# A change to a kernel

A Trainium2 kernel in raw Bass. Each change is traced through the code before it is run; then its result is given, and at the end why.

## The inputs

From the reference program:

~~~python
kernel_name = 'mk_perceiver_d2_seqx_r2_0c2e60'
~~~

The reference program's inputs, by name, type and shape:

~~~text
x: float32 [4, 128, 512]
ctx_1024: float32 [4, 2048, 512]
L0_xattn_Wq: float32 [512, 512]
L0_xattn_bq: float32 [512]
L0_xattn_Wk: float32 [512, 512]
L0_xattn_bk: float32 [512]
L0_xattn_Wv: float32 [512, 512]
L0_xattn_bv: float32 [512]
L0_xattn_Wo: float32 [512, 512]
L0_xattn_bo: float32 [512]
L0_attn_W_in: float32 [2320, 512]
L0_attn_conv_w: float32 [1280, 4]
L0_attn_conv_b: float32 [1280]
L0_attn_dt_bias: float32 [16]
L0_attn_A_log: float32 [16]
L0_attn_D_param: float32 [16]
L0_attn_norm_w: float32 [1024]
L0_attn_W_out: float32 [512, 1024]
L0_ffn_gate_w: float32 [8, 512]
L0_ffn_gate_b: float32 [8]
L0_ffn_expert_bias: float32 [8]
L0_ffn_w1: float32 [8, 512, 2048]
L0_ffn_b1: float32 [8, 2048]
L0_ffn_w2: float32 [8, 2048, 512]
L0_ffn_b2: float32 [8, 512]
L1_xattn_w_q: float32 [512, 512]
L1_xattn_b_q: float32 [512]
L1_xattn_w_kv: float32 [512, 1024]
L1_xattn_b_kv: float32 [1024]
L1_xattn_w_out: float32 [512, 512]
L1_xattn_b_out: float32 [512]
L1_attn_Wq: float32 [512, 512]
L1_attn_bq: float32 [512]
L1_attn_Wk: float32 [512, 512]
L1_attn_bk: float32 [512]
L1_attn_Wv: float32 [512, 512]
L1_attn_bv: float32 [512]
L1_attn_Wo: float32 [512, 512]
L1_attn_bo: float32 [512]
L1_ffn_gate_w: float32 [8, 512]
L1_ffn_w_gate: float32 [8, 256, 512]
L1_ffn_w_up: float32 [8, 256, 512]
L1_ffn_w_down: float32 [8, 512, 256]
~~~

## The kernel

This version passes the check below. Parts that the changes do not touch are left out, as marked.

~~~python
from contextlib import ExitStack
import math
import concourse.bass as bass
from concourse import mybir
F32 = mybir.dt.float32
ALU = mybir.AluOpType
ACT = mybir.ActivationFunctionType
AX = mybir.AxisListType
P = 128
B = 4
T = B * P
D = 512
KD = D // P
Z = 2048
ZB = 512
NZB = Z // ZB
# ... lines 17 to 25 left out
E = 8
# ... lines 27 to 29 left out
MORE = (T - 1) // P
TILES = E + MORE
# ... lines 32 to 53 left out
        self.ready, self.read = sems[0], dict(zip(("act", "dve", "exp"), sems[1:]))
        self.number, self.reader, self.count, self.at, self.before = {}, {}, {}, {}, {}
# ... lines 56 to 77 left out
def build(nc, a, out):
    ctx = ExitStack()
    with ctx:
# ... lines 81 to 102 left out
        csum_blk = sb("csum_blk", [P, B * NZB, KD])
# ... lines 104 to 117 left out
        ctx_raw = overlay("ctx_raw", 36 * KB, [P, NZB, KD, ZB])
        ctx_hi = overlay("ctx_hi", 4 * KB, [P, NZB, KD, ZB], F32R)
        ctx_lo = overlay("ctx_lo", 36 * KB, [P, NZB, KD, ZB], F32R)
# ... lines 121 to 187 left out
        tokens_at = [nc.dram_tensor(f"tokens_at{n}", ((TILES + 1) * P, D), F32, kind="Internal").ap() for n in range(2)]
# ... lines 189 to 221 left out
        ctx_loaded = [sem(f"ctx_loaded{j}") for j in range(NZB)]
# ... lines 223 to 230 left out
        k_moved = [sem(f"k_moved{j}") for j in range(NZB)]
# ... lines 232 to 357 left out
        PROLOGUE = NZB + ZC // 2
# ... lines 359 to 363 left out
        def kv_bank(tile):
            return tile % 8 if isinstance(tile, int) and tile < PROLOGUE else 7
        block = ctx.enter_context(nc.Block())
        @block.sync
        def _(sp):
            def wait_in_loop(semaphore, value):
                sp.wait_ge(semaphore, value)
                sp.sem_inc(sp_waited, 1)
            for b in range(B):
                sp.dma_start(X[:, b], a["x"][b]).then_inc(x_loaded[b], 16)
            sp.dma_start(wq0[:], a["wq0"]).then_inc(w0_loaded, 16)
            sp.dma_start(cols[:], a["cols"]).then_inc(consts_loaded, 16)
            sp.dma_start(bv0[:], a["bv0"]).then_inc(consts_loaded, 16)
            sp.dma_start(w_raw[:], a["w_kv0"]).then_inc(w_loaded, 16)
            for j in range(NZB):
                sp.dma_start(ctx_raw[:, j], a["ctxT"][0, j]).then_inc(ctx_loaded[j], 16)
            def move_k(k, g, j):
                wait_in_loop(k_read, k + 1)
                for r in range(4):
                    sp.dma_start(K_rows[g % 2][j * DK:(j + 1) * DK, r], K_tile[j % 2][r * DK:(r + 1) * DK])\
                      .then_inc(k_moved[j], 16)
            for j in range(NZB):
                move_k(j, 0, j)
            for i in range(2):
                move_k(NZB + i, 1, i)
            sp.wait_ge(zeros_made, 1)
# ... lines 390 to 396 stand in the diff
                        j = i - 8
                        wait_in_loop(kv_tile, b * 2 * H + (PROLOGUE + tiles_before(i) + 1))
                        sp.dma_start(ctx_raw[:, j], a["ctxT"][bass.ds(b + 1, 1), j].rearrange("o p k z -> (o p) k z"))\
                          .then_inc(ctx_loaded[j], 16)
            for i in range(2, H - G):
                move_k((B - 1) * H + NZB + i, i // 4 + 1, i % 4)
            sp.wait_ge(kv_tile, PROLOGUE + 2 * H * B - 12)
            for j in range(NZB):
                sp.wait_ge(k_moved[j], 64 * B * G)
            sp.dma_start(wo0, a["wo0"]).then_inc(wo0_loaded, 16)
            for dst, src in ((w_xbc, "w_xbc"), (w_zdt, "w_zdt"), (w_out, "w_out")):
                sp.dma_start(dst, a[src]).then_inc(wB_loaded, 16)
            sp.wait_ge(o_written, B * G + 2)
            sp.dma_start(rows[:], a["rows"]).then_inc(rows_loaded, 16)
            def quarter_loads(e, q):
                sp.dma_start(w1q[q], a["w1"][bass.ds(e, 1), q].rearrange("o p f -> (o p) f"))\
                  .then_inc(w1_loaded[q], 16)
                sp.dma_start(w2q[q], a["w2"][bass.ds(e, 1), q].rearrange("o p k f -> (o p) k f"))\
                  .then_inc(w2_loaded[q], 16)
            sp.wait_ge(gated_ready, B)
            for q in range(4):
                quarter_loads(0, q)
            sp.wait_ge(tiles2.read["dve"], tiles2.count[("mo", B - 1)])
            sp.dma_start(b2, a["b2"]).then_inc(b2_loaded, 16)
            for dst, src in ((ctx_head, "ctx_head"), (wqA, "wqA"), (wkA, "wkA"), (wvA, "wvA"), (woA, "woA")):
                sp.dma_start(dst, a[src]).then_inc(wD_loaded, 16)
            def token_rows(l, t):
                wait_in_loop(gathered[l], t)
                src = tokens_at[l].rearrange("(t p) d -> t p d", p=P)
                src = src[t] if isinstance(t, int) else src[bass.ds(t, 1)].rearrange("o p d -> (o p) d")
                sp.dma_start(rows_in, src).then_inc(rows_in_loaded[l], 16)
            def tile_loads(t, e):
                token_rows(0, t)
                for q in range(4):
                    wait_in_loop(h_written, t * 4 + q + 1)
                    wait_in_loop(quarter_done, t * 4 + q + 1)
# ... lines 433 to 442 stand in the diff
            for dst, src in ((wqB, "wqB"), (wkB, "wkB"), (wvB, "wvB"), (woB, "woB")):
                sp.dma_start(dst, a[src]).then_inc(wE_loaded, 16)
            sp.wait_ge(tiles3.ready, tiles3.number[("o3", B - 1)] + 1)
            def small_loads(n, e):
                for dst, src in ((wg[n], "wg"), (wu[n], "wu"), (wd[n], "wd")):
                    sp.dma_start(dst, a[src][bass.ds(e, 1)].rearrange("o p k f -> (o p) k f"))\
                      .then_inc(wF_loaded[n], 16)
            for n in range(2):
                sp.wait_ge(down_done, n + 1)
                small_loads(n, n)
# ... lines 453 to 459 stand in the diff
                    small_loads(n, i * 2 + n)
            sp.wait_ge(experts_known[1], 1)
            for t in range(E, TILES):
                token_rows(1, t)
                sp.wait_ge(down_done, t + 1)
                small_loads(t % 2, sp.value_load(expert_int[0:1, t - E:t - E + 1], min_val=0, max_val=E - 1))
            token_rows(1, TILES)
            for b in range(B):
                sp.wait_ge(out_copied[b % 2], b // 2 + 1)
                sp.dma_start(out[b], X[:, b]).then_inc(stored, 16)
            sp.wait_ge(stored, B * 16)
        @block.gpsimd
        def _(pool):
            def scatter_tokens(l):
                pool.wait_ge(zeros_stored, 2 * (TILES + 1) * 16)
                pool.wait_ge(slot_known[l], 1)
                for b in range(B):
                    pool.indirect_dma_start(tokens_at[l], bass.IndirectOffsetOnAxis(ap=slot_int[:, b:b + 1], axis=0),
                                            xn[:, b], None).then_inc(scattered[l], 16)
            def near_diagonal(m, start, keep, fill, pattern, channel, made, count):
                pool.memset(m, start).then_inc(made, 1)
                pool.wait_ge(made, count)
# ... lines 482 to 495 left out
            def queries(n, batch, g, splits):
                if not (isinstance(n, int) and n < 2):
                    pool.wait_ge(scores_ready, n * 8 - 8)
                pool.wait_ge(ctx_split, splits)
                for r in range(4):
                    d = slice(r * DK, (r + 1) * DK)
                    own = xn[d, batch, g * P:(g + 1) * P] if isinstance(batch, int) else \
                        xn[d, bass.ds(batch, 1), g * P:(g + 1) * P].rearrange("p o t -> p (o t)")
                    for j in range(NZB):
                        ins = pool.tensor_copy(q_rows[g % 2][j * DK:(j + 1) * DK, r], own)
                    ins.then_inc(q_copied, 1)
                    pool.wait_ge(q_copied, n * 4 + (r + 1))
                pool.sem_inc(q_ready, 1)
            def split_context(m, n):
                j, k = n // 2, slice(n % 2 * 2, n % 2 * 2 + 2)
                pool.wait_ge(ctx_hi_made, m + 1)
                pool.wait_ge(ctx_summed, m + 1)
                pool.tensor_tensor(ctx_lo[:, j, k], ctx_raw[:, j, k], ctx_hi[:, j, k].bitcast(F32), ALU.subtract)\
                    .then_inc(ctx_split, 1)
            for n in range(2 * NZB):
                split_context(n, n)
            for m in range(G):
                tiles1.wait_read(pool, ("q0", m))
            queries(0, 0, 0, 2 * NZB)
            queries(1, 0, 1, 2 * NZB)
# ... lines 521 to 527 stand in the diff
                    for n in range(half * NZB, (half + 1) * NZB):
                        split_context(b * 2 * NZB + (2 * NZB + n), n)
                    queries(b * G + (G + half), b + 1, half, b * 2 * NZB + (2 * NZB + (half + 1) * NZB))
            queries((B - 1) * G + 2, B - 1, 2, B * 2 * NZB)
            queries((B - 1) * G + 3, B - 1, 3, B * 2 * NZB)
            pool.wait_ge(o_written, B * G + 2)
            near_diagonal(upper[:], 1.0, ALU.is_ge, 0.0, [[1, P]], -1, masks_made, 1)
            near_diagonal(later[:], 1.0, ALU.is_gt, 0.0, [[-1, P]], 1, masks_made, 3)
            near_diagonal(causal[:], 0.0, ALU.is_gt, -MASK, [[0, 4], [-1, P]], 1, masks_made, 5)
            pool.memset(ones[:], 1.0).then_inc(masks_made, 1)
            pool.iota(count[:], [[1, P]], base=0, channel_multiplier=0, allow_small_or_imprecise_dtypes=True)\
                .then_inc(masks_made, 1)
            pool.iota(own[:], [[0, 8]], base=0, channel_multiplier=1, allow_small_or_imprecise_dtypes=True)\
                .then_inc(masks_made, 1)
            pool.wait_ge(tiles2.ready, tiles2.number[("o0", B - 1)] + 1)
            pool.memset(pre.rearrange("p m (b t) -> p m b t", b=B)[:, :, :, 0:TAPS - 1], 0.0)\
                .then_inc(pad_zero, 1)
            pool.wait_ge(rows_loaded, 16)
            for b in range(B):
                tiles2.wait_read(pool, ("xt", b, 1))
                pool.tensor_tensor(xD[:, b], xtok[:, b], row("d_param"), ALU.mult).then_inc(xD_ready, 1)
            tiles2.wait_ready(pool, ("gt", B - 1))
            pool.wait_ge(masks_made, 9)
# ... lines 551 to 563 left out
        def _(act):
# ... lines 565 to 572 left out
            def turn_read(tiles, st, dst):
                for b in range(B):
                    turn_read_one(tiles, st, dst, b)
            def turn_read_one(tiles, st, dst, b):
                tiles.wait_ready(act, (st, "turn", b))
                act.activation(dst[:, :, b * P:(b + 1) * P],
# ... lines 579 to 586 left out
            def k_tile(n, tile, g, j):
# ... lines 588 to 590 left out
                elif not (isinstance(n, int) and n == 0):
# ... lines 592 to 609 left out
            def context_rounded(batch, n):
                j, k = n // 2, slice(n % 2 * 2, n % 2 * 2 + 2)
                act.wait_ge(ctx_loaded[j], batch * 16 + 16)
                act.activation(ctx_hi[:, j, k], ctx_raw[:, j, k], ACT.Copy)\
                   .then_inc(ctx_hi_made, 1)
            def head(s, i, tile, b=None, before=True, partial=True, scores=True, project=True, more_context=True):
                if partial:
                    partial_output(s - 2)
                if before:
                    probs_read(s - 1, 0)
                if project:
                    k_tile(b * G + (i // 4 + 1), tile, (i // 4 + 1) % G, i % 4)
                if more_context and 10 <= i <= 13:
                    context_rounded(b + 1, 2 * (i - 10) + 1)
                if before:
                    probs_read(s - 1, 2)
                if scores:
                    exps(s, i)
                if more_context and 9 <= i <= 12:
                    context_rounded(b + 1, 2 * (i - 9))
            for n in range(2 * NZB):
                context_rounded(0, n)
            for j in range(NZB):
# ... lines 633 to 639 stand in the diff
                head((B - 1) * H + i, i, (B - 1) * 2 * H + PROLOGUE + tiles_before(i), B - 1, before=i <= H, scores=i < H,
                     project=i < H - G, more_context=False)
            turn_read(tiles2, "a0", xnT)
            std(1)
            turn_read(tiles2, "n1", xnT)
            act.wait_ge(pad_zero, 1)
            preb = pre.rearrange("p m (b t) -> p m b t", b=B)
            def conv_sigmoid(m):
                act.wait_ge(conv_acc, m + 1)
                if m >= 4:
                    act.wait_ge(conv_ready, m - 3)
                act.activation(sig[:, m % 4], conv[:, m], ACT.Sigmoid).then_inc(conv_sig, 1)
            for m in range(CB):
                tiles2.wait_ready(act, ("xbc", m))
                act.activation(preb[:, m, :, TAPS - 1:], ps[:, tiles2.bank(("xbc", m))].rearrange("p (b t) -> p b t", b=B),
                               ACT.Copy).then_inc(tiles2.read["act"], 1)
                if m >= 2:
                    conv_sigmoid(m - 2)
            conv_sigmoid(CB - 2)
            conv_sigmoid(CB - 1)
            act.wait_ge(dt_in, 1)
            act.activation(dts[:, 2], dts[:, 1], ACT.Exp, scale=-1.0).then_inc(dt_step_act, 1)
            act.wait_ge(dt_in, 2)
# ... lines 663 to 676 left out
            for n, (b, q) in enumerate(SEG):
                tiles2.wait_ready(act, ("seg", b, q))
                if n >= 4:
                    tiles2.wait_ready(act, ("y", b - 1, 1))
                act.activation(decay[:, n % 4], ps[:, tiles2.bank(("seg", b, q))], ACT.Exp)\
                   .then_inc(tiles2.read["act"], 1)
            for b in range(B):
                act.wait_ge(gated_ready, b + 1)
                step(act.activation(sqj, gated[:, b], ACT.Square, accum_out=small[:, 4, b:b + 1]))
            act.sem_inc(sq_ready, 1)
            act.wait_ge(dt_in, 3)
            act.activation(small[:, 6], small[:, 5], ACT.Sqrt).then_inc(sq_ready, 1)
            for b in range(B):
                for f in range(2):
                    tiles2.wait_ready(act, ("gturn", b, f))
                    act.activation(gT[:, 4 * f:4 * f + 4, b * P:(b + 1) * P],
                                   ps[:, tiles2.bank(("gturn", b, f))].rearrange("p (k t) -> p k t", k=4),
                                   ACT.Copy).then_inc(tiles2.read["act"], 1)
            std(2)
            turn_read(tiles2, "n2", xnT)
            tiles2.wait_ready(act, "oneT")
            act.activation(onehotT, ps[0:E, tiles2.bank("oneT")], ACT.Copy).then_inc(tiles2.read["act"], 1)
            def tile_tokens(l, t):
# ... lines 700 to 706 stand in the diff
                    for m in range(4):
                        ins = act.activation(hT[q % 2][:, m], ps[:, q % 2, m * P:(m + 1) * P], ACT.Relu,
                                             bias=w1q[q][:, KD * FQ + m:KD * FQ + m + 1])
                    ins.then_inc(h_written, 1)
                tile_tokens(0, t + 1)
            act.wait_ge(combined[0], TILES + 1)
            for b in range(B):
                act.activation(X[:, b], ps[:, 4 + b], ACT.Copy).then_inc(x_copied, 1)
            def small_attention(st, norm, kbias, wait_w):
                std(norm)
                turn_read(tiles3, "n" + st, xnT)
                for m in range(G):
                    tiles3.wait_ready(act, ("k" + st, m))
                    act.activation(kT[:, m], ps[:, tiles3.bank(("k" + st, m))], ACT.Identity,
                                   bias=col(kbias, m)).then_inc(tiles3.read["act"], 1)
                base = 0 if st == "3" else B * G
                def exps(b, r):
                    n = b * 4 + r
                    act.wait_ge(sm_max, base + n + 1)
                    if b >= 2:
                        tiles3.wait_ready(act, ("t" + st, b - 2, r))
                    for g in range(G):
# ... lines 729 to 758 left out
                        for r in following:
                            exps(b + 1, r)
                        turned_read(b, 0)
                        turned_read(b, 2)
                    else:
                        turned_read(b, 0)
                        for r in following[:1]:
                            exps(b + 1, r)
                        turned_read(b, 2)
                        for r in following[1:]:
                            exps(b + 1, r)
                values_read(B - 1)
            row0v = small[:, 4:8]
            small_attention("3", 3, "bk1", 9)
            small_attention("4", 4, "bk2", 9)
            std(5)
            turn_read(tiles3, "n5", xnT)
            act.wait_ge(choice_ready, 1)
            act.activation(topv[:, 1], topv[:, 0], ACT.Sigmoid).then_inc(choice_ready, 1)
            def gate(t):
                act.wait_ge(gu_tile, t * 2 + 1)
                act.wait_ge(hu_ready, t + 1)
                act.activation(sgF, ps[:, 0, 0:IB * P].rearrange("p (m s) -> p m s", m=IB), ACT.Sigmoid)\
# ... lines 782 to 788 stand in the diff
            act.wait_ge(combined[1], TILES + 1)
            for b in range(0, B, 2):
                act.activation(X[:, b], ps[:, 4 + b], ACT.Copy).then_inc(out_copied[0], 1)
        @block.vector
        def _(dve):
            steps = [0]
            def step(ins):
                steps[0] += 1
                ins.then_inc(dve_step, 1)
                dve.wait_ge(dve_step, steps[0])
            def last_step(ins):
                steps[0] += 1
                ins.then_inc(dve_step, 1)
            def rsqrt(v, r, t):
                step(dve.reciprocal(r, r))
                step(dve.tensor_tensor(t, v, r, ALU.mult))
                step(dve.tensor_tensor(t, t, r, ALU.mult))
                step(dve.tensor_scalar(t, t, -0.5, 1.5, ALU.mult, ALU.add))
                step(dve.tensor_tensor(r, r, t, ALU.mult))
            def layernorm(n, with_stats=True):
                if with_stats:
                    for b in range(B):
                        if n == 0:
# ... lines 812 to 822 left out
                for b in range(B):
                    dve.tensor_scalar(xn[:, b], X[:, b], mv[:, b, 0:1], small[:, 1, b:b + 1],
                                      ALU.subtract, ALU.mult).then_inc(xn_ready[n], 1)
            def add_output(tiles, st, bias=None):
                if bias is not None:
                    for b in range(B):
                        ins = dve.tensor_tensor(X[:, b], X[:, b], row(bias), ALU.add)
                    step(ins)
                for b in range(B):
                    tiles.wait_ready(dve, (st, b))
                    ins = dve.tensor_tensor(X[:, b], ps[:, tiles.bank((st, b))], X[:, b], ALU.add)
                    ins.then_inc(tiles.read["dve"], 1)
                    if b >= 1:
                        tiles.wait_read(dve, (st, b - 1))
                        dve.bn_stats(stats[:, b - 1], X[:, b - 1])
                tiles.wait_read(dve, (st, B - 1))
                step(dve.bn_stats(stats[:, B - 1], X[:, B - 1]))
            dve.wait_ge(consts_made, 8)
            layernorm(0)
            for n in range(2):
                dve.wait_ge(w_hi_made, n + 1)
                dve.tensor_tensor(w_lo[:, n], w_raw[:, n], w_hi[:, n].bitcast(F32), ALU.subtract).then_inc(w_split, 1)
            dve.wait_ge(consts_loaded, 32)
            def context_sum(batch, n):
                j, k = n // 2, slice(n % 2 * 2, n % 2 * 2 + 2)
                dve.wait_ge(ctx_loaded[j], batch * 16 + 16)
                dst = csum_blk[:, j, k] if isinstance(batch, int) else \
                    csum_blk[:, bass.ds(batch * NZB + j, 1), k].rearrange("p o k -> p (o k)")
                dve.tensor_reduce(dst, ctx_raw[:, j, k], AX.X, ALU.add).then_inc(ctx_summed, 1)
            for n in range(NZB):
                context_sum(0, n)
            for m in range(G):
                if m == G // 2:
                    for n in range(NZB, 2 * NZB):
                        context_sum(0, n)
                tiles1.wait_ready(dve, ("q0", m))
                dve.tensor_scalar(xn[:, :, m * P:(m + 1) * P],
                                  ps[:, tiles1.bank(("q0", m))].rearrange("p (b t) -> p b t", b=B), col("bq0", m), QSCALE,
                                  ALU.add, ALU.mult).then_inc(tiles1.read["dve"], 1)
            tiles1.wait_read(dve, ("q0", G - 1))
            def v_tile(tile, v, pair):
                dve.wait_ge(kv_tile, tile + 1)
                dve.tensor_tensor(V[pair][:, 2 * v:2 * v + 2], ps[:, kv_bank(tile)].rearrange("p (c d) -> p c d", c=2),
                                  bv0[:, pair * 2 * P:(pair + 1) * 2 * P].unsqueeze(1).to_broadcast([P, 2, 2 * P]),
                                  ALU.add).then_inc(v_read, 1)
            def maxima(s, i):
                for c in range(2):
                    dve.wait_ge(scores_ready, 2 * s + c + 1)
                    ins = dve.tensor_reduce(negmax[:, i % 2, 1 + c:2 + c], ps[:, 2 * c:2 * c + 2], AX.XY, ALU.max)
                ins.then_inc(max_part, 1)
                dve.wait_ge(max_part, s + 1)
                dve.tensor_scalar(negmax[:, i % 2, 0:1], negmax[:, i % 2, 1:2], negmax[:, i % 2, 2:3], -1.0,
                                  ALU.max, ALU.mult).then_inc(max_ready, 1)
# ... lines 876 to 886 left out
            def group_output(n, g, batch):
                dve.wait_ge(folded, n * 4 + 4)
                dst = xn[:, batch, g * P:(g + 1) * P] if isinstance(batch, int) else \
                    xn[:, bass.ds(batch, 1), g * P:(g + 1) * P].rearrange("p o t -> p (o t)")
                dve.tensor_tensor(dst.rearrange("p (h d) -> p h d", h=4),
                                  ps[:, 6, g % 2 * P:(g % 2 + 1) * P].rearrange("p (h d) -> p h d", h=4),
                                  osum[:, 2].unsqueeze(2).to_broadcast([P, 4, DK]), ALU.mult).then_inc(o_written, 1)
            def head(s, i, tile, b=None, before=True, partial=True, scores=True, project=True, values=True,
                     more_context=True):
                if scores:
                    maxima(s, i)
                if partial and i % 4 == 1:
                    group_output(b * G + (i // 4 - 1), i // 4 - 1, b)
                if before:
                    probs_read(s - 1, 1)
                if more_context and 10 <= i <= 13:
                    context_sum(b + 1, 2 * (i - 10) + 1)
                if before:
                    probs_read(s - 1, 3)
                if more_context and 9 <= i <= 12:
                    context_sum(b + 1, 2 * (i - 9))
                if before and i % 4 == 0:
                    row_factors(b * G + (i // 4 - 1), i // 4 - 1)
                if values:
                    for k, v in enumerate(value_tiles(i)[0]):
                        v_tile(tile + (1 + k if project else k), v, value_tiles(i)[1])
            for j in range(NZB):
                v_tile(3 * j + 1, 2 * j, 0)
# ... lines 915 to 921 stand in the diff
                head((B - 1) * H + i, i, (B - 1) * 2 * H + PROLOGUE + tiles_before(i), B - 1, before=i <= H,
                     scores=i < H, project=i < H - G, values=i < 8, more_context=False)
            dve.wait_ge(rows_loaded, 16)
            dve.wait_ge(masks_made, 9)
            add_output(tiles2, "o0", "bo0")
            layernorm(1, with_stats=False)
            preb = pre.rearrange("p m (b t) -> p m b t", b=B)
            def silu(m):
                dve.wait_ge(conv_sig, m + 1)
                dve.tensor_tensor(conv[:, m], conv[:, m], sig[:, m % 4], ALU.mult).then_inc(conv_ready, 1)
            for m in range(CB):
                cm = conv[:, m].rearrange("p (b t) -> p b t", b=B)
                tiles2.wait_read(dve, ("xbc", m))
                step(dve.tensor_scalar(cm, preb[:, m, :, 0:P], col("conv_w", m * TAPS), col("conv_b", m),
                                       ALU.mult, ALU.add))
                for k in range(1, TAPS):
                    ins = dve.scalar_tensor_tensor(cm, preb[:, m, :, k:k + P], col("conv_w", m * TAPS + k), cm,
                                                   ALU.mult, ALU.add)
                    if k < TAPS - 1:
                        step(ins)
                ins.then_inc(conv_acc, 1)
                if m >= 1:
                    silu(m - 1)
# ... lines 945 to 1098 left out
                ins.then_inc(pick_ready[l], 1)
            def put_tile(l):
                dve.tensor_scalar(put[:], slot_row, own[:, 0:1], None, ALU.is_equal).then_inc(put_ready[l], 1)
            def first_tile(tiles, l):
                pick_tile(l)
                tiles.wait_ready(dve, "slot_row")
                dve.tensor_copy(slot_row, ps[:, tiles.bank("slot_row")]).then_inc(tiles.read["dve"], 1)
                tiles.wait_read(dve, "slot_row")
                put_tile(l)
                for y in (y_hi, y_lo):
                    ins = dve.tensor_scalar(y[:], xn[:, 0], 0.0, None, ALU.mult)
                ins.then_inc(y_written[l], 1)
            def next_put(l, t):
                dve.wait_ge(combined[l], t + 1)
                dve.tensor_scalar(own[:, 0:1], own[:, 0:1], float(P), None, ALU.add).then_inc(tile_step[l], 1)
                dve.wait_ge(tile_step[l], t + 1)
                put_tile(l)
            def tile_output(l, t):
                dve.tensor_copy(y_hi[:], ps[:, 2]).then_inc(y_rounded[l], 1)
                dve.wait_ge(y_rounded[l], t + 1)
                dve.tensor_tensor(y_lo[:], ps[:, 2], y_hi[:].bitcast(F32), ALU.subtract).then_inc(y_written[l], 1)
            step(dve.tensor_scalar(own[:, 0:1], own[:, 0:1], -float(P), None, ALU.add))
            first_tile(tiles2, 0)
# ... lines 1122 to 1128 stand in the diff
            def small_attention(st, norm, qbias, vbias, obias):
                layernorm(norm, with_stats=(st == "3"))
                for m in range(G):
                    tiles3.wait_ready(dve, ("q" + st, m))
                    dve.tensor_scalar(qT[:, m], ps[:, tiles3.bank(("q" + st, m))], col(qbias, m),
                                      1.0 if st == "3" else QSCALE, ALU.add, ALU.mult)\
                       .then_inc(tiles3.read["dve"], 1)
                S4 = lambda v: v.rearrange("p (h z) -> p h z", h=4)
                for b in range(B):
                    ins = dve.tensor_tensor(X[:, b], X[:, b], row(obias), ALU.add)
                last_step(ins)
                def value_read(b):
                    tiles3.wait_ready(dve, ("v" + st, b))
                    dve.tensor_tensor(vt[:, b], ps[:, tiles3.bank(("v" + st, b))], row(vbias), ALU.add)\
                       .then_inc(tiles3.read["dve"], 1)
                def score_max(b, r):
                    tiles3.wait_ready(dve, ("s" + st, b, r))
                    dve.tensor_reduce(row_max[:, r], S4(ps[:, tiles3.bank(("s" + st, b, r))]), AX.X, ALU.max,
                                      negate=True).then_inc(sm_max, 1)
                def turned_read(b, r):
                    tiles3.wait_ready(dve, ("t" + st, b, r))
                    dve.tensor_copy(prT[:, r], ps[:, tiles3.bank(("t" + st, b, r))]).then_inc(tiles3.read["dve"], 1)
                def output_added(b):
# ... lines 1152 to 1202 left out
                        output_added(b)
                    tiles3.wait_read(dve, ("o" + st, b))
                    ins = dve.bn_stats(stats[:, b], X[:, b])
                step(ins)
            small_attention("3", 3, "bq1", "bv1", "bo1")
            small_attention("4", 4, "bq2", "bv2", "bo2")
            layernorm(5, with_stats=False)
            gating(tiles3, "gate1", False)
            dve.sem_inc(choice_ready, 1)
            dve.wait_ge(choice_ready, 2)
            step(dve.tensor_scalar(own[:, 0:1], own[:, 0:1], -float(TILES * P), None, ALU.add))
            route_tokens(tiles3, 1)
            def small_expert(t):
                dve.wait_ge(g_sig, t + 1)
                dve.wait_ge(down_done, t + 2)
                dve.tensor_tensor(huF, ps[:, 0, 0:IB * P].rearrange("p (m s) -> p m s", m=IB), sgF, ALU.mult)\
                   .then_inc(hu_step, 1)
                dve.wait_ge(hu_step, t + 1)
                dve.wait_ge(gu_tile, t * 2 + 2)
                dve.tensor_tensor(huF, huF, ps[:, 1, 0:IB * P].rearrange("p (m s) -> p m s", m=IB), ALU.mult)\
                   .then_inc(hu_ready, 1)
                next_put(1, t)
# ... lines 1225 to 1231 stand in the diff
            dve.wait_ge(combined[1], TILES + 1)
            for b in range(1, B, 2):
                dve.tensor_copy(X[:, b], ps[:, 4 + b]).then_inc(out_copied[1], 1)
        @block.tensor
        def _(pe):
            def turn(tiles, st, src, wait):
                for b in range(B):
                    wait(b)
                    tiles.wait_free(pe, (st, "turn", b))
                    for k in range(KD):
                        ins = pe.transpose(ps[:, tiles.bank((st, "turn", b)), k * P:(k + 1) * P],
                                           src[:, b, k * P:(k + 1) * P], ident[:])
                    ins.then_inc(tiles.ready, 1)
            def by_channel(tiles, key, w, m, xT, width=P):
                tiles.wait_free(pe, key)
                for k in range(KD):
                    ins = pe.matmul(ps[:, tiles.bank(key)], w[:, k, m * P:(m + 1) * P], xT[:, k],
                                    start=(k == 0), stop=(k == KD - 1))
                ins.then_inc(tiles.ready, 1)
            def by_token(tiles, key, xT, b, w, lo, hi, chunks=KD):
                tiles.wait_free(pe, key)
                for k in range(chunks):
# ... lines 1254 to 1275 left out
            def wait_v(count):
                if not (isinstance(count, int) and count == 0):
# ... lines 1278 to 1329 left out
            def head(s, i, n, tile, v0, before=True, partial=True, scores=True, project=True, more_values=True):
# ... lines 1331 to 1340 left out
                if project:
                    if i % H >= 12:
                        pe.wait_ge(ctx_split, n * 2 + (2 * NZB + 2 * (i % H - 12) + 2))
                    if last_was_v:
                        wait_v(v0)
                    else:
                        pe.wait_ge(k_read, s + NZB)
# ... lines 1348 to 1353 left out
                if vt:
                    pe.wait_ge(k_read, s + (NZB + 1))
# ... lines 1356 to 1358 left out
                if len(vt) > 1:
                    wait_v(v0 + 1)
                    project_v(tile + 2, vt[1], pair)
                if before:
                    values(s - 1, i - 1, n + (i - 1) // 4, 3)
            pe.wait_ge(w_split, 2)
            for j in range(NZB):
                if j == 1:
                    tiles1.wait_read(pe, ("q0", G - 1))
                pe.wait_ge(ctx_split, 2 * j + 2)
                if j == 3:
                    wait_v(1)
                project_k(3 * j, 0, j)
                if j == 2:
                    pe.wait_ge(k_read, 1)
                if j == 3:
                    wait_v(2)
                project_v(3 * j + 1, 2 * j, 0)
                if j == 3:
                    pe.wait_ge(k_read, 2)
                project_v(3 * j + 2, 2 * j + 1, 0)
            pe.wait_ge(k_read, NZB)
            pe.wait_ge(fold_made, 3)
# ... lines 1382 to 1388 stand in the diff
            for i in range(2, H + 2):
                head((B - 1) * H + i, i, (B - 1) * G, (B - 1) * 2 * H + PROLOGUE + tiles_before(i),
                     (B - 1) * H + ZC // 2 + values_before(i), before=i <= H, scores=i < H, project=i < H - G,
                     more_values=i < 8)
            turn(tiles2, "a0", xn, lambda b: pe.wait_ge(o_written, B * G + 2))
            tiles2.wait_read(pe, ("a0", "turn", B - 1))
            pe.wait_ge(wo0_loaded, 16)
            for b in range(B):
                by_token(tiles2, ("o0", b), xnT, b, wo0, 0, D)
            turn(tiles2, "n1", xn, lambda b: pe.wait_ge(xn_ready[1], b + 1))
            tiles2.wait_read(pe, ("n1", "turn", B - 1))
            pe.wait_ge(wB_loaded, 48)
            for m in range(CB):
                by_channel(tiles2, ("xbc", m), w_xbc, m, xnT)
            for b in range(B):
                by_token(tiles2, ("dt", b), xnT, b, w_zdt, DI, DI + H)
            for b in range(B):
                for f in range(2):
                    by_token(tiles2, ("z", b, f), xnT, b, w_zdt, f * 512, (f + 1) * 512)
            for b in range(B):
                for f in range(2):
                    key = ("xt", b, f)
                    pe.wait_ge(conv_ready, 4 * f + 4)
# ... lines 1412 to 1496 left out
                ins.then_inc(combined[l], 1)
            def hidden(t, q):
                pe.wait_ge(w1_loaded[q], t * 16 + 16)
                pe.wait_ge(h_written, t * 4 + q + 3)
                for m in range(4):
                    for k in range(KD):
                        ins = pe.matmul(ps[:, q % 2, m * P:(m + 1) * P], w1q[q][:, k * FQ + m * P:k * FQ + (m + 1) * P],
                                        xg[:, k], start=(k == 0), stop=(k == KD - 1))
                ins.then_inc(h_quarter, 1)
            def project(t, q):
                pe.wait_ge(w2_loaded[q], t * 16 + 16)
                pe.wait_ge(h_written, t * 4 + q + 5)
                if q == 0:
                    pe.wait_ge(y_written[0], t + 1)
                for m in range(4):
                    ins = pe.matmul(ps[:, 2], hT[q % 2][:, m], w2q[q][:, m],
                                    start=(q == 0 and m == 0), stop=(q == 3 and m == 3))
                ins.then_inc(quarter_done, 1)
            tiles2.wait_read(pe, "oneT")
            slot_product(tiles2, 0)
            gather(0)
            pe.wait_ge(b2_loaded, 16)
# ... lines 1519 to 1525 stand in the diff
                    if q < 3:
                        hidden(t, q + 1)
                    else:
                        turn_tokens(0, t + 1)
                    if q == 0:
                        combine(0, t)
                    project(t, q)
            combine(0, TILES)
            pe.wait_ge(xg_ready[0], TILES + 1)
            def small_attention(st, norm, wq, wk, wv, wo, kvT):
                turn(tiles3, "n" + st, xn, lambda b: pe.wait_ge(xn_ready[norm], b + 1))
                tiles3.wait_read(pe, ("n" + st, "turn", B - 1))
                pe.wait_ge(*((wD_loaded, 5 * 16) if st == "3" else (wE_loaded, 4 * 16)))
                for m in range(G):
                    by_channel(tiles3, ("q" + st, m), wq, m, xnT)
                for m in range(G):
                    by_channel(tiles3, ("k" + st, m), wk, m, kvT)
                by_token(tiles3, ("v" + st, 0), kvT, 0, wv, 0, D)
                tiles3.wait_read(pe, ("q" + st, G - 1))
                tiles3.wait_read(pe, ("k" + st, G - 1))
                def scores(b):
                    t = slice(b * P, (b + 1) * P)
# ... lines 1548 to 1610 left out
            turn(tiles3, "n5", xn, lambda b: pe.wait_ge(xn_ready[5], b + 1))
            tiles3.wait_read(pe, ("n5", "turn", B - 1))
            g1 = cols[:, COL["gate1"][0]:COL["gate1"][1]].rearrange("p (k e) -> p k e", k=KD)
            for b in range(B):
                by_token(tiles3, ("gate1", b), xnT, b, g1, 0, E)
            rank_products(tiles3, 1)
            slot_product(tiles3, 1)
            gather(1)
            for b in range(B):
                pe.matmul(ps[:, 4 + b], ident[:], X[:, b], start=True, stop=True)
            def small_expert(t, i, n):
                pe.wait_ge(wF_loaded[n], i * 48 + 48)
                pe.wait_ge(xg_ready[1], t + 1)
                pe.wait_ge(hu_ready, t + 1)
                for bank, w in ((0, wg[n]), (1, wu[n])):
                    for m in range(IB):
                        for k in range(KD):
                            ins = pe.matmul(ps[:, bank, m * P:(m + 1) * P], w[:, k, m * P:(m + 1) * P], xg[:, k],
                                            start=(k == 0), stop=(k == KD - 1))
                    ins.then_inc(gu_tile, 1)
                turn_tokens(1, t + 1)
                combine(1, t)
                pe.wait_ge(hu_ready, t + 2)
# ... lines 1634 to 1640 stand in the diff
            combine(1, TILES)
def _cols(v):
    return v.reshape(-1, 128).T
def _chunks(w):
    i, o = w.shape
    return w.reshape(i // 128, 128, o).transpose(1, 0, 2)
def kernel(**inputs):
    import numpy as np
    import concourse.bacc as bacc
    from concourse import mybir as _mybir
    from concourse.bass_utils import run_bass_kernel_spmd
    v = {k: np.asarray(x) for k, x in inputs.items()}
    kvw, kvb = v["L1_xattn_w_kv"], v["L1_xattn_b_kv"]
    ctx = v["ctx_1024"]
    w_in = v["L0_attn_W_in"].T
    d_xbc, d_dt = DI, DI + CB * P
    arrays = {
        "x": v["x"],
        "ctxT": ctx.reshape(B, NZB, ZB, KD, P).transpose(0, 1, 4, 3, 2),
        "ctx_head": ctx[:, :P].reshape(B, P, KD, P).transpose(3, 2, 0, 1).reshape(P, KD, T),
        "wq0": _chunks(v["L0_xattn_Wq"].T),
        "w_kv0": np.stack([_chunks(v[n].T) for n in ("L0_xattn_Wk", "L0_xattn_Wv")], axis=1),
        "bv0": np.broadcast_to(v["L0_xattn_bv"], (P, D)),
# ... lines 1664 to 1698 left out
~~~

## The check

Each version is built for the chip and then run in the instruction-level simulator with its race detector on. The run must end, and the outputs must be finite and agree with the reference within bounds. A version can fail by a data race, a semaphore race, a deadlock, NaN or inf, wrong values, a read of memory that it has not written, or a refusal by the build. The simulator fills memory that was never written with NaN and refuses most reads of bytes that still belong to an earlier tile. The race detector takes semaphore waits and drains, with what follows from them, as order. Queue order serves between TensorE's matmuls and transposes, except in the row-tile case below; on another engine it does not order a compute instruction's write after an earlier compute instruction's read, whatever the distance. It also counts as data races, when nothing orders them, two engines on one PSUM bank and 32-partition quadrant, reads included; two matmuls from different row tiles of one tiling mode into one bank and quadrant; and two Pool instructions in which different Q7 cores both read or both write the same 16 partitions, the cores being counted from each operand's start partition. A wait on an engine's compute instruction covers its earlier compute instructions. Most reads of SBUF or PSUM bytes last written under another tensor's name are refused, padding included.

## Change 1, to the kernel above

~~~diff
--- before.py
+++ after.py
@@ -390,7 +390,7 @@
             for to in tokens_at:
                 for t in range(TILES + 1):
                     sp.dma_start(to[t * P:(t + 1) * P], zeros[:]).then_inc(zeros_stored, 16)
-            with sp.Fori(0, B - 1) as b:
+            for b in range(0, B - 1):
                 for i in range(2, H + 2):
                     move_k(b * H + (NZB + i), (i // 4 + 1) % G, i % 4)
                     if 8 <= i < 8 + NZB:
@@ -433,10 +433,10 @@
                     quarter_loads(e, q)
             sp.wait_ge(scattered[0], 16 * B)
             tiles2.wait_read(sp, "slot_row")
-            with sp.Fori(1, E) as t:
+            for t in range(1, E):
                 tile_loads(t, t)
             sp.wait_ge(experts_known[0], 1)
-            with sp.Fori(E, TILES) as t:
+            for t in range(E, TILES):
                 tile_loads(t, sp.value_load(expert_int[0:1, bass.ds(t - E, 1)], min_val=0, max_val=E - 1))
             token_rows(0, TILES)
             sp.wait_ge(h_written, 4 * TILES + 4)
@@ -453,7 +453,7 @@
             sp.wait_ge(scattered[1], 16 * B)
             tiles3.wait_read(sp, "slot_row")
             token_rows(1, 1)
-            with sp.Fori(1, E // 2) as i:
+            for i in range(1, E // 2):
                 for n in range(2):
                     token_rows(1, i * 2 + n)
                     wait_in_loop(down_done, i * 2 + n + 1)
@@ -521,7 +521,7 @@
             pool.wait_ge(w_split, 2)
             pool.memset(zeros[:], 0.0).then_inc(zeros_made, 1)
             pool.wait_ge(zeros_made, 1)
-            with pool.Fori(0, B - 1) as b:
+            for b in range(0, B - 1):
                 queries(b * G + 2, b, 2, b * 2 * NZB + 2 * NZB)
                 queries(b * G + 3, b, 3, b * 2 * NZB + 2 * NZB)
                 for half in range(2):
@@ -633,7 +633,7 @@
                 k_tile(0, 3 * j, 0, j)
             head(0, 0, PROLOGUE, 0, before=False, partial=False, more_context=False)
             head(1, 1, PROLOGUE + tiles_before(1), 0, partial=False, more_context=False)
-            with act.Fori(0, B - 1) as b:
+            for b in range(0, B - 1):
                 for i in range(2, H + 2):
                     head(b * H + i, i, b * 2 * H + (PROLOGUE + tiles_before(i)), b)
             for i in range(2, H + 2):
@@ -700,7 +700,7 @@
                 act.wait_ge(gathered[l], t + 1)
                 act.activation(xg, ps[:, 3].rearrange("p (k s) -> p k s", k=KD), ACT.Copy).then_inc(xg_ready[l], 1)
             tile_tokens(0, 0)
-            with act.Fori(0, TILES) as t:
+            for t in range(0, TILES):
                 for q in range(4):
                     act.wait_ge(h_quarter, t * 4 + q + 1)
                     act.wait_ge(quarter_done, t * 4 + q + 3)
@@ -782,7 +782,7 @@
                    .then_inc(g_sig, 1)
                 tile_tokens(1, t + 1)
             tile_tokens(1, 0)
-            with act.Fori(0, TILES // 2) as i:
+            for i in range(0, TILES // 2):
                 for n in range(2):
                     gate(i * 2 + n)
             gate(TILES - 1)
@@ -915,7 +915,7 @@
                 v_tile(3 * j + 2, 2 * j + 1, 0)
             head(0, 0, PROLOGUE, before=False, partial=False, more_context=False)
             head(1, 1, PROLOGUE + tiles_before(1), partial=False, more_context=False)
-            with dve.Fori(0, B - 1) as b:
+            for b in range(0, B - 1):
                 for i in range(2, H + 2):
                     head(b * H + i, i, b * 2 * H + (PROLOGUE + tiles_before(i)), b)
             for i in range(2, H + 2):
@@ -1122,7 +1122,7 @@
             step(dve.tensor_reduce(csum[:].rearrange("p k b -> p b k"),
                                    csum_blk[:].rearrange("p (b n) k -> p b k n", b=B), AX.X, ALU.add))
             dve.sem_inc(csum_ready, 1)
-            with dve.Fori(0, TILES) as t:
+            for t in range(0, TILES):
                 next_put(0, t)
                 dve.wait_ge(quarter_done, t * 4 + 8)
                 tile_output(0, t)
@@ -1225,7 +1225,7 @@
                 dve.wait_ge(down_done, t + 3)
                 tile_output(1, t)
             first_tile(tiles3, 1)
-            with dve.Fori(0, TILES // 2) as i:
+            for i in range(0, TILES // 2):
                 for n in range(2):
                     small_expert(i * 2 + n)
             small_expert(TILES - 1)
@@ -1382,7 +1382,7 @@
             wait_v(ZC // 2)
             head(0, 0, 0, PROLOGUE, ZC // 2, before=False, partial=False)
             head(1, 1, 0, PROLOGUE + tiles_before(1), ZC // 2 + values_before(1), partial=False)
-            with pe.Fori(0, B - 1) as b:
+            for b in range(0, B - 1):
                 for i in range(2, H + 2):
                     head(b * H + i, i, b * G, b * 2 * H + (PROLOGUE + tiles_before(i)),
                          b * H + (ZC // 2 + values_before(i)))
@@ -1519,7 +1519,7 @@
             for b in range(B):
                 pe.matmul(ps[:, 4 + b], ident[:], X[:, b], start=True, stop=False)
                 pe.matmul(ps[:, 4 + b], onehotT[:, b * P:(b + 1) * P], b2, start=False, stop=True)
-            with pe.Fori(0, TILES) as t:
+            for t in range(0, TILES):
                 pe.wait_ge(xg_ready[0], t + 1)
                 hidden(t, 0)
                 for q in range(4):
@@ -1634,7 +1634,7 @@
                 for m in range(IB):
                     ins = pe.matmul(ps[:, 2], huF[:, m], wd[n][:, m], start=(m == 0), stop=(m == IB - 1))
                 ins.then_inc(down_done, 1)
-            with pe.Fori(0, TILES // 2) as i:
+            for i in range(0, TILES // 2):
                 for n in range(2):
                     small_expert(i * 2 + n, i, n)
             small_expert(TILES - 1, TILES // 2, 0)
~~~

### Trace

1. Hunks in the diff's order.
- sync, attention loop: `b` becomes a Python int 0..2. Touches `K_rows`, `ctx_raw`, `k_read`, `k_moved`, `kv_tile`, `ctx_loaded`.
- sync, two expert loops: `t` is int 1..7, then 8..10. Touches `rows_in`, `w1q`, `w2q`, `h_written`, `quarter_done`, and an index into `expert_int`.
- sync, second expert layer: `i` is int 1..3. Touches `rows_in`, `wg/wu/wd`, `down_done`.
- gpsimd: `b` is int 0..2. Touches `q_rows`, `xn`, `ctx_lo`, `ctx_split`, `q_copied`, `q_ready`.
- scalar, three loops: heads (`b`), MoE tiles (`t` 0..10), gates (`i` 0..4). Touches `ctx_hi`, `hT`, `sgF`, PSUM banks 0, 1 and 3.
- vector, three loops: heads (`b`), `next_put`/`tile_output` (`t`), `small_expert` (`i`). Touches `csum_blk`, `xn`, `V`, `y_hi`, `y_lo`, `huF`.
- tensor, three loops: heads, MoE tiles, small experts. Touches the bank chosen by `kv_bank` and banks 0..3.
No semaphore, buffer or wait is added or removed. The loop variable changes kind, so every `isinstance(..., int)` test may take another branch.

2. Trip counts. `MORE = (512 - 1) // 128` = 3 and `TILES` = 8 + 3 = 11. Unrolled ranges: 0..2, 1..7, 8..10, 1..3, 0..10 and 0..4. They equal the former `Fori` bounds, and the tails after them (`small_expert(TILES - 1)`, `token_rows(0, TILES)`) are unchanged. Sums match.

3. Does `kv_bank` change? It is `return tile % 8 if isinstance(tile, int) and tile < PROLOGUE else 7`. In the loops `tile` is `b * 2 * H + (PROLOGUE + tiles_before(i))` or more. With b = 0 that is at least `PROLOGUE`, so the result is 7 as for a symbolic tile. The drained trips after the loop already pass ints and get 7. The second condition, `tile < PROLOGUE`, closes this.

4. Does `queries` drop its wait? The guard is `if not (isinstance(n, int) and n < 2)`. Loop values are `b*G + 2`, `b*G + 3` and `b*G + (G + half)`: 2, 3, 4, 5 at b = 0, and larger later. None is below 2, so `pool.wait_ge(scores_ready, n * 8 - 8)` stays. The operand becomes `xn[d, batch, g * P:(g + 1) * P]` with the real batch: `b` for groups 2 and 3, `b + 1` for 0 and 1. It names the same bytes as the `bass.ds(batch, 1)` form.

5. `k_tile` has `elif not (isinstance(n, int) and n == 0):`. Its loop argument is `b * G + (i // 4 + 1)` with i from 2, so at least 1. `wait_v` has `if not (isinstance(count, int) and count == 0)`; the count includes `ZC // 2`, so it is positive. Both waits survive. The branch bodies are left out, though post-loop calls already use ints.

6. `token_rows`: `src = src[t] if isinstance(t, int) else ...`. Row block t is picked in both forms, and `token_rows(1, 1)` used the int form before. `tile_loads(t, t)` passes an int e into `a["w1"][bass.ds(e, 1), q]`, as `quarter_loads(0, q)` did. For t = 8, 9, 10, `bass.ds(t - E, 1)` gives columns 0, 1, 2 of `expert_int`, in range for the second layer's slice form too.

7. `group_output`: `dst = xn[:, batch, g * P:(g + 1) * P] if isinstance(batch, int)`. The batch is kept: at b = 1 it writes row 1. Same bytes as before.

8. `context_sum` on the vector engine has the remaining printed branch:
`dst = csum_blk[:, j, k] if isinstance(batch, int) else csum_blk[:, bass.ds(batch * NZB + j, 1), k].rearrange(...)`.
Does the int branch include the batch? It does not: the row is `j` alone. It was correct while ints meant batch 0, as in `context_sum(0, n)`. In the loop the callers are `context_sum(b + 1, 2 * (i - 10) + 1)` and `context_sum(b + 1, 2 * (i - 9))`. With b a Python int, `b + 1` is 1, 2, 3, all ints.

9. By hand, with `NZB` = 4 and `csum_blk` of shape [P, 16, 4]. Prologue: n = 0..7 writes rows 0..3, both column pairs. Trip b = 0, i = 9, n = 0: j = 0, k = 0:2, destination row 0, where the former form wrote row 4. At i = 13, n = 7: j = 3, k = 2:4, row 3 instead of row 7. Trip b = 1: rows 0..3 instead of 8..11. Trip b = 2: rows 0..3 instead of 12..15. The post-loop heads have `more_context=False`, so nothing else there writes sums. Rows 4..15 lose their only printed writer.

10. Is the repeated write to rows 0..3 a race first? Both writers are the vector engine, and each head contains `dve.wait_ge(max_part, s + 1)` on the engine's own later increments. Such a wait covers earlier instructions, so batch 0's sums finish before batch 1's are written. `ctx_summed` still increments once per call, and the wait `pool.wait_ge(ctx_summed, m + 1)` still counts right. The loop runs on.

11. Who reads rows 4..15? Before the vector engine's MoE loop:
`step(dve.tensor_reduce(csum[:]..., csum_blk[:].rearrange("p (b n) k -> p b k n", b=B), AX.X, ALU.add))`.
It takes all 16 rows: batch 0 uses 0..3, batch 1 uses 4..7, batch 2 uses 8..11, batch 3 uses 12..15. The last three are unwritten in every printed line. `csum_blk` comes from `sb(...)` rather than `overlay(...)`, and the former program filled it completely, so no clear was needed. Lines that could hold a memset are left out. If one existed, the outcome would be wrong sums for all four batches; nothing printed points to one.

12. Remaining places. `context_rounded` and `split_context` index only j and k, and use the batch only in wait values: at b = 0, i = 9, `batch * 16 + 16` = 32, the second load of `ctx_loaded[0]`. The MoE and small-expert loops use t and i in wait values and token rows only; `wF_loaded[n]` waits run 48, 96, up to 240, then 288 in the tail. No deadlock appears. Three unrolled `value_load` calls resemble the second layer's already unrolled ones.

13. Weighing. The one fault is the int branch of `context_sum`, certain on every schedule. It runs quietly through attention and is first met when the reduce reads `csum_blk` rows 4..15, which nobody wrote. The simulator holds NaN there, so a report as NaN is the near alternative, and wrong values only if an unseen clear exists. The forecast is a read of memory never written.

Verdict before the run: it reads memory that it has not written, or goes out of bounds (chance of passing: 3 in 100).

### Result

The version read memory that it had not written, or went out of bounds.

~~~text
RuntimeError: Attempt to read data for sbuf tensor csum_blk (id: 19) accessed memory that's partially uninitialized
~~~

## Trying a fix

Step 8 of the trace found this fault, and steps 9 and 11 the rows: the tensor `csum_blk` of the message is the one whose rows 4..15 stay unwritten. The repair must put the batch into the int branch, `batch * NZB + j`, which still gives row `j` for batch 0.

~~~diff
--- before.py
+++ after.py
@@ -847,5 +847,5 @@
                 j, k = n // 2, slice(n % 2 * 2, n % 2 * 2 + 2)
                 dve.wait_ge(ctx_loaded[j], batch * 16 + 16)
-                dst = csum_blk[:, j, k] if isinstance(batch, int) else \
+                dst = csum_blk[:, batch * NZB + j, k] if isinstance(batch, int) else \
                     csum_blk[:, bass.ds(batch * NZB + j, 1), k].rearrange("p o k -> p (o k)")
                 dve.tensor_reduce(dst, ctx_raw[:, j, k], AX.X, ALU.add).then_inc(ctx_summed, 1)
~~~

With int batches 0 to 3 the rows become 0..3, 4..7, 8..11 and 12..15, so all 16 rows of `csum_blk` are written before the reduce, at the places of the symbolic form. No wait, count or space changes. The remaining risk is a second fault behind this one: an integer test in a left-out line, or something in the unrolled expert loops that the run has not yet reached. That risk is small. Chance of passing: 88 in 100.

The patched version passed the check.

The patched version passed the check, which confirms the cause and the row arithmetic; it was not run on a chip. The patch cures the fault: each batch's sums get their own rows. It adds no order and gives up nothing, since all the loops stay unrolled. The pass also ends the forecast's doubt about left-out integer tests, as far as the simulator shows. No other printed integer branch needs mending.

## Why change 1 failed

The deciding rule, that unwritten bytes may as a rule not be read, comes from the check; the wrong row comes from the code. Before the change the symbolic `b` took the branch with `bass.ds(batch * NZB + j, 1)`, and ints reached `context_sum` only as batch 0. A chip would be harmed too (not run): batches 1..3 would sum stale SBUF, and batch 0's rows would hold batch 3's sums.

The trace in hindsight. The forecast was right, and for the right cause. Step 8 decided it by reading the int branch of `context_sum` and the int callers; step 9 counted the lost rows, and step 11 found the reader. One sentence of step 12 is false, without effect on the forecast: it says that the MoE and small-expert loops use `t` and `i` in wait values and token rows only, but on sync `tile_loads(t, t)` and `small_loads(n, i * 2 + n)` also pass them as the expert index of the weight loads, and `bass.ds(t - E, 1)` indexes `expert_int`. Those addresses contain the index in int form too, so no fault follows. The result settles step 11's doubt about left-out lines: no unseen clear fills `csum_blk`, since the read was refused as uninitialized. It also settles step 13's choice between this and a NaN report. Step 5 rested partly on branch bodies that are left out; the patched version, which keeps the unrolled loops and passes, supports it in the simulator. The same pass supports the closings in steps 3, 4, 6 and 7, and step 12's finding that no deadlock appears.

To carry over. When a hardware loop is unrolled into Python ints, evaluate every `isinstance(..., int)` branch with the new values and check that it names the same bytes and keeps the same waits as the symbolic form did.
